# A change to a kernel

A Trainium2 kernel in raw Bass for eight cores. Each change is traced through the code before it is run; then its result is given, and at the end why.

## The inputs

From the reference program:

~~~python
kernel_name = 'mk_dlrm_tower_d1_rec_r8_9b49f5'
~~~

The reference program's inputs, by name, type and shape, before any split over the cores:

~~~text
dense_ctx: float32 [1024, 16]
ids: int32 [1024, 39]
tbl_0: float32 [1250, 16]
tbl_1: float32 [12500, 16]
tbl_2: float32 [1250, 16]
tbl_3: float32 [125000, 16]
tbl_4: float32 [12500, 16]
tbl_5: float32 [1000, 16]
tbl_6: float32 [12500, 16]
tbl_7: float32 [125000, 16]
tbl_8: float32 [1250, 16]
tbl_9: float32 [125000, 16]
tbl_10: float32 [1000, 16]
tbl_11: float32 [12500, 16]
tbl_12: float32 [1000, 16]
tbl_13: float32 [1250, 16]
tbl_14: float32 [125000, 16]
tbl_15: float32 [1250, 16]
tbl_16: float32 [12500, 16]
tbl_17: float32 [1000, 16]
tbl_18: float32 [125000, 16]
tbl_19: float32 [1250, 16]
tbl_20: float32 [1000, 16]
tbl_21: float32 [125000, 16]
tbl_22: float32 [125000, 16]
tbl_23: float32 [1000, 16]
tbl_24: float32 [125000, 16]
tbl_25: float32 [1000, 16]
tbl_26: float32 [12500, 16]
tbl_27: float32 [125000, 16]
tbl_28: float32 [125000, 16]
tbl_29: float32 [1000, 16]
tbl_30: float32 [12500, 16]
tbl_31: float32 [125000, 16]
tbl_32: float32 [1000, 16]
tbl_33: float32 [125000, 16]
tbl_34: float32 [12500, 16]
tbl_35: float32 [125000, 16]
tbl_36: float32 [12500, 16]
tbl_37: float32 [125000, 16]
tbl_38: float32 [1000, 16]
W_top1: float32 [400, 512]
b_top1: float32 [512]
W_top2: float32 [512, 256]
b_top2: float32 [256]
W_top3: float32 [256, 1]
L0_rec_f0: float32 [1521, 128]
L0_rec_f1: float32 [4992, 128]
L0_rec_f2: float32 [4992, 128]
~~~

## The kernel

This version passes the check below.

~~~python
from contextlib import ExitStack
import concourse.bass as bass
from concourse import mybir
ALU = mybir.AluOpType
ACT = mybir.ActivationFunctionType
AX = mybir.AxisListType
F32 = mybir.dt.float32
F32R = mybir.dt.float32r
I32 = mybir.dt.int32
CORES = 8
BATCH = 1024
ROWS = BATCH // CORES
P = 128
F = 39
D = 16
M = 128
CR = P // D
CHUNKS = ROWS // CR
BLOCKS = [[0], [1]] + [[c, c + 1] for c in range(2, CHUNKS - 2, 2)] + [[CHUNKS - 2], [CHUNKS - 1]]
NB = len(BLOCKS)
WIDEST = 2 * P
HID1, HID2 = 512, 256
H1T, H2T = HID1 // P, HID2 // P
SH = 3
L0 = 7
XP = F + 1
KR = SH * XP
COPIES = -(-(KR + SH * (L0 - 1)) // F)
PARTS = ((0, 3), (3, 6), (6, 7))
NP = len(PARTS)
FIELDS_AT_ONCE = {1: 13, 2: 8}
GATHERS = [-(-F // FIELDS_AT_ONCE[len(b)]) for b in BLOCKS]
GATHERS_BEFORE = 15
GATHERS_IN = [4, 3, 5, 5, 5, 5, 0, 0, 0, 0]
assert GATHERS_BEFORE + sum(GATHERS_IN) == sum(GATHERS) and len(GATHERS_IN) == NB
GATHER0 = [sum(GATHERS[:b]) for b in range(NB)]
ONCHIP = 2
IDS_FIRST = GATHER0[ONCHIP]
FG = FIELDS_AT_ONCE[1]
FU = 4
GROUPS = -(-F // FU)
UNITS = [(b, c, g) for b in range(NB) for g in range(GROUPS) for c in BLOCKS[b]]
UNIT0 = [sum(GROUPS * len(x) for x in BLOCKS[:b]) for b in range(NB)]
UR = 5
PR = 8
AR = 2
W1_PIECES = [(0, 8), (8, 16), (16, 24), (24, 32), (32, 36), (36, F)]
HALF = P // 2
HR = CR // 2
WARM_FIRST, WARM_SECOND = 10, 1
W1_BY_POOL = {12: (4, 5)}
LATE_FROM, LATE_AT_ONCE = 5, 3
def fields_of(g):
    return min(FU, F - FU * g)
ALONE = {0: (1, 3, 5, 6, 8), 1: (1, 3, 5, 7, 9), CHUNKS - 2: (3, 5, 7, 8, 9), CHUNKS - 1: (3, 5, 7, 8)}
def on_vector(c, g):
    if g == 0:
        return False
    if c in ALONE:
        return g in ALONE[c]
    return c % 2 == 0
VECTOR = [u for u in UNITS if on_vector(*u[1:])]
VECTOR_OF = {c: [u for u in VECTOR if u[1] == c] for c in range(CHUNKS)}
SUMMED = [c for c in range(CHUNKS) if VECTOR_OF[c]]
SEEDS = [u for u in UNITS if u[1] in SUMMED and u[2] == 0]
POOLED = [u for u in UNITS if u not in VECTOR and u not in SEEDS]
POOLED_OF = {c: [u for u in POOLED if u[1] == c] for c in range(CHUNKS)}
BY_POOL = [c for c in range(CHUNKS) if POOLED_OF[c]]
LAST = CHUNKS - 1
MIXED = [c for c in BY_POOL if c in SUMMED]
JOINED = [c for c in MIXED if c < 2]
FOLDED = [c for c in BY_POOL if c not in MIXED or c in JOINED]
BY_VECTOR = [c for c in SUMMED if c not in JOINED]
MERGE_GROUPS = (4,)
MERGED = {(b, c, g): (b, c, g + 1) for b in range(2, NB) for c in BLOCKS[b][1:] for g in MERGE_GROUPS}
SUMMANDS_OF = {c: [u for u in POOLED_OF[c] if u not in MERGED and u != UNITS[-1]] for c in range(CHUNKS)}
ADDED = [u for u in POOLED if u in SUMMANDS_OF[u[1]][1:]]
def weighed(u, fields=None):
    at = VECTOR.index(u)
    return sum(fields_of(v[2]) for v in VECTOR[:at]) + (fields_of(u[2]) if fields is None else fields)
def additions(u):
    mine = SUMMANDS_OF[u[1]]
    return ADDED.index(mine[1] if u == mine[0] else u) + 1
def merges(b):
    return [u for u in MERGED if u[0] == b]
def width(b):
    return P * len(BLOCKS[b])
def row0(b):
    return CR * BLOCKS[b][0]
def gather_rows(b, i):
    at = FIELDS_AT_ONCE[len(BLOCKS[b])]
    return min(at, F - at * i) * CR * len(BLOCKS[b])
PE_TURN, PE_G, PE_L0 = 1, 9.5, (5, 6, 8)
DVE_Z, DVE_M0, DVE_SUMS = (0, 0.5, 1.5), 8, 8.5
POOL_JOIN = 0
ACT_COLS, ACT_M0, ACT_G = 1, 7.5, (9.5, 9.5)
FIRST_TURN, FIRST_ROT, FIRST_M0, FIRST_DIAG = 1, 3, (8, 8), 6
FIRST_SPREAD, FIRST_COLS = 0, 1
FIRST_Z, FIRST_L0 = (3, 3, 4), (6, 7, 8)
W1_AFTER = {2: (3,)}
ACT_DIAG, MERGE_LATER = 6.5, 3
def place(b, tenths):
    return int(tenths * len(BLOCKS[b]) * GROUPS / 10)
def parts_at(b, tenths, first):
    return [t if b == 0 else place(b, t) for t in (first if b == 0 else tenths)]
def cin_tower(nc, a, out):
    with ExitStack() as ctx:
        def sb(name, shape, dt=F32):
            return ctx.enter_context(nc.sbuf_tensor(name, shape, dt))
        def ps(name, shape):
            return ctx.enter_context(nc.psum_tensor(name, shape, F32))
        def sem(name):
            return ctx.enter_context(nc.semaphore(name))
        w0 = sb("w0", [P, L0, M])
        w1_hi = sb("w1_hi", [P, F, M], F32R)
        w1_lo = sb("w1_lo", [P, F, M], F32R)
        w2 = sb("w2", [P, F, M])
        wt1 = sb("wt1", [P, 3, HID1])
        wt1_ctx = sb("wt1_ctx", [D, HID1])
        wt2 = sb("wt2", [P, H1T, HID2])
        wt3 = sb("wt3", [P, H2T])
        bt1 = sb("bt1", [P, H1T])
        bt2 = sb("bt2", [P, H2T])
        ident = sb("ident", [P, P])
        mask = sb("mask", [P, HR])
        warm = sb("warm", [P, 1])
        ids = sb("ids", [P, 2, sum(GATHERS)], I32)
        at_row = sb("at_row", [P, sum(GATHERS)], I32)
        emb = sb("emb", [P, sum(GATHERS), D])
        ctx_t = sb("ctx_t", [D, ROWS])
        row_sel = sb("row_sel", [P, CR])
        field_sel = sb("field_sel", [P, P // CR])
        e_x = sb("e_x", [P, F // FG, P])
        x_wrap = sb("x_wrap", [P, 4 * F])
        x_base = sb("x_base", [P, KR])
        base_sb = sb("base_sb", [P, P])
        x_rot = sb("x_rot", [P, 2, L0 + 1, WIDEST])
        z = sb("z", [P, L0, WIDEST])
        m0_hi = sb("m0_hi", [P, 2, WIDEST], F32R)
        m0_lo = sb("m0_lo", [P, 2, WIDEST], F32R)
        x_cols = sb("x_cols", [P, CHUNKS, F])
        prod = sb("prod", [P, PR, FU, M])
        acc_p = sb("acc_p", [P, AR, FU, M])
        half = sb("half", [P, 2, M])
        acc_v = sb("acc_v", [P, AR, FU, M])
        m1 = sb("m1", [P, CHUNKS, M])
        x_diag = sb("x_diag", [P, CHUNKS, F + 1, HR])
        g2 = sb("g2", [P, F + 1, ROWS])
        sums0 = sb("sums0", [P, ROWS])
        sums2 = sb("sums2", [P, ROWS])
        h1 = sb("h1", [P, H1T, ROWS])
        h2 = sb("h2", [P, H2T, ROWS])
        y = sb("y", [1, ROWS])
        w1_in = g2[:, 0:F]
        w0_swapped = prod[:, 0:2].rearrange("p a f m -> p (a f) m")[:, 0:L0]
        u_ps = ps("u_ps", [P, UR, FU * M])
        m0_ps = ps("m0_ps", [P, 512])
        g_ps = [ps("g_ps_low", [P, 512]), ps("g_ps_high", [P, 512])]
        x_dram = {b: nc.dram_tensor(f"x_block{b}", (COPIES * F, CR * len(BLOCKS[b]), D), F32, kind="Internal").ap()
                  for b in range(ONCHIP, NB)}
        s_ids_first = sem("s_ids_first")
        s_ids = sem("s_ids")
        s_at_row = sem("s_at_row")
        s_ident = sem("s_ident")
        s_warm = sem("s_warm")
        s_sel = sem("s_sel")
        s_e_x = sem("s_e_x")
        s_wrap = sem("s_wrap")
        s_rot = sem("s_rot")
        s_base_sb = sem("s_base_sb")
        s_gather = [sem(f"s_gather{col}") for col in range(sum(GATHERS))]
        s_stored = {b: sem(f"s_stored{b}") for b in range(ONCHIP, NB)}
        s_x = {b: sem(f"s_x{b}") for b in range(ONCHIP, NB)}
        s_x_rest = {b: sem(f"s_x_rest{b}") for b in range(ONCHIP, NB)}
        s_w0_in = sem("s_w0_in")
        s_masks = sem("s_masks")
        s_w1_in = [sem(f"s_w1_in{p}") for p in range(len(W1_PIECES))]
        s_w0 = sem("s_w0")
        s_w1_hi = sem("s_w1_hi")
        s_w1_lo = [sem(f"s_w1_lo{p}") for p in range(len(W1_PIECES))]
        s_mask_field = sem("s_mask_field")
        s_late = sem("s_late")
        s_turned = sem("s_turned")
        s_cols = sem("s_cols")
        s_z = sem("s_z")
        s_l0 = sem("s_l0")
        s_m0_hi = sem("s_m0_hi")
        s_m0_lo = sem("s_m0_lo")
        s_sums0 = sem("s_sums0")
        s_u = sem("s_u")
        s_acc = sem("s_acc")
        s_prod = sem("s_prod")
        s_add = sem("s_add")
        s_merged = sem("s_merged")
        s_half = sem("s_half")
        s_fold = sem("s_fold")
        s_seed = sem("s_seed")
        s_join = sem("s_join")
        s_last = sem("s_last")
        s_sum_half = sem("s_sum_half")
        s_sum = sem("s_sum")
        s_diag = sem("s_diag")
        s_g = sem("s_g")
        s_g2 = sem("s_g2")
        s_l2 = sem("s_l2")
        s_z2 = sem("s_z2")
        s_h1_ps = sem("s_h1_ps")
        s_h1_act = sem("s_h1_act")
        s_h2_act = sem("s_h2_act")
        s_h1 = sem("s_h1")
        s_h2_ps = sem("s_h2_ps")
        s_h2 = sem("s_h2")
        s_y_ps = sem("s_y_ps")
        s_y = sem("s_y")
        s_out = sem("s_out")
        LATE = [*((w2[:, lo:hi], a["w2"][:, lo:hi]) for lo, hi in W1_PIECES),
                (wt1[:], a["wt1"]), (wt1_ctx[:], a["wt1_ctx"]), (wt2[:], a["wt2"]),
                (wt3[:], a["wt3"]), (bt1[:], a["bt1"]), (bt2[:], a["bt2"]), (ctx_t[:], a["ctx"])]
        assert len(LATE) <= LATE_AT_ONCE * (NB - LATE_FROM)
        def load_w1(eng, p):
            lo, hi = W1_PIECES[p]
            half = (lo + hi + 1) // 2
            eng.dma_start(w1_in[:, lo:half], a["w1"][:, lo:half]).then_inc(s_w1_in[p], 16)
            eng.dma_start(w1_in[:, half:hi], a["w1"][:, half:hi]).then_inc(s_w1_in[p], 16)
        def load_w0(eng, dst, src):
            half = L0 // 2
            eng.dma_start(dst[0:KR, 0:half], src[:, 0:half]).then_inc(s_w0_in, 16)
            eng.dma_start(dst[0:KR, half:L0], src[:, half:L0]).then_inc(s_w0_in, 16)
        def h1_bank(m):
            return (u_ps[:, (len(UNITS) - UR + m) % UR] if m else m0_ps)[:, 0:ROWS]
        base_ps = m0_ps[:, 2 * P:3 * P]
        def rotated(k0, k1):
            j, at = (0, k0) if k1 <= 3 else (1, k0 - 3)
            return g_ps[j][:, P * at:P * (at + k1 - k0)].rearrange("p (k n) -> p k n", n=P)
        def wait_m1(eng, c):
            if c in BY_VECTOR:
                eng.wait_ge(s_sum, BY_VECTOR.index(c) + 1)
            else:
                eng.wait_ge(s_fold, FOLDED.index(c) + 1)
        def wait_bank(eng, i):
            u = UNITS[i]
            if on_vector(*u[1:]):
                eng.wait_ge(s_acc, weighed(u))
            elif u in SEEDS:
                eng.wait_ge(s_seed, SEEDS.index(u) + 1)
            else:
                eng.wait_ge(s_prod, POOLED.index(u) + 1)
        block = ctx.enter_context(nc.Block())
        @block.sync
        def _(sp):
            def store_x(b):
                rows, at = CR * len(BLOCKS[b]), FIELDS_AT_ONCE[len(BLOCKS[b])]
                for i in range(GATHERS[b]):
                    n, col = gather_rows(b, i), GATHER0[b] + i
                    sp.wait_ge(s_gather[col], 16)
                    sp.dma_start(bass.AP(x_dram[b].tensor, at * i * rows * D, [[D, n], [F * rows * D, COPIES], [1, D]]),
                                 emb[0:n, col, :].unsqueeze(1).broadcast_to([n, COPIES, D])).then_inc(s_stored[b], 16)
            def load_x(b):
                sp.wait_ge(s_stored[b], 16 * GATHERS[b])
                if b >= ONCHIP + 2:
                    sp.wait_ge(s_z, NP * (b - 1))
                    sp.wait_ge(s_turned, b - 1)
                n, slot = width(b), b % 2
                k1 = PARTS[0][1]
                for k, done in ((range(0, k1), s_x[b]), (None, s_x[b]), (range(k1, L0), s_x_rest[b])):
                    if k is None:
                        sp.dma_start(x_rot[0:KR, slot, L0, 0:n],
                                     bass.AP(x_dram[b].tensor, 0, [[0, SH], [n, XP], [1, n]])).then_inc(done, 16)
                    else:
                        sp.dma_start(x_rot[0:KR, slot, k.start:k.stop, 0:n],
                                     bass.AP(x_dram[b].tensor, SH * n * k.start, [[n, KR], [SH * n, len(k)], [1, n]]))\
                            .then_inc(done, 16)
            sp.dma_start(ids[:, :, 0:IDS_FIRST], a["ids"][:, :, 0:IDS_FIRST]).then_inc(s_ids_first, 16)
            sp.dma_start(ident[:], a["ident"]).then_inc(s_ident, 16)
            sp.dma_start(mask[:], a["mask"]).then_inc(s_masks, 16)
            sp.dma_start(ids[:, :, IDS_FIRST:], a["ids"][:, :, IDS_FIRST:]).then_inc(s_ids, 16)
            store_x(ONCHIP)
            for b in range(ONCHIP, NB):
                load_x(b)
                if b >= LATE_FROM:
                    for dst, src in LATE[LATE_AT_ONCE * (b - LATE_FROM):LATE_AT_ONCE * (b - LATE_FROM + 1)]:
                        sp.dma_start(dst, src).then_inc(s_late, 16)
                if b + 1 < NB:
                    store_x(b + 1)
            sp.wait_ge(s_y, 1)
            sp.dma_start(out, y[:]).then_inc(s_out, 16)
            sp.wait_ge(s_out, 16)
        @block.gpsimd
        def _(pool):
            def gather(b, i):
                n, col = gather_rows(b, i), GATHER0[b] + i
                nc.gpsimd.indirect_dma_start(
                    emb[0:n, col, :], None, a["tables"],
                    bass.IndirectOffsetOnAxis(ap=at_row[0:n, col:col + 1], axis=0)).then_inc(s_gather[col], 16)
            def add(u):
                b, c, g = u
                n, nth = fields_of(g), SUMMANDS_OF[c].index(u)
                place_in = BY_POOL.index(c)
                slot = place_in % AR
                pool.wait_ge(s_prod, POOLED.index(u) + 1)
                for merged in (v for v in MERGED if MERGED[v] == u):
                    pool.wait_ge(s_merged, list(MERGED).index(merged) + 1)
                if nth == 1:
                    if place_in >= AR:
                        old = BY_POOL[place_in - AR]
                        if old in FOLDED:
                            pool.wait_ge(s_half, FOLDED.index(old) + 1)
                        else:
                            pool.wait_ge(s_join, MIXED.index(old) + 1)
                    before = prod[:, POOLED.index(SUMMANDS_OF[c][0]) % PR, 0:n]
                else:
                    pool.wait_ge(s_add, additions(SUMMANDS_OF[c][nth - 1]))
                    before = acc_p[:, slot, 0:n]
                nc.gpsimd.tensor_tensor(acc_p[:, slot, 0:n], before, prod[:, POOLED.index(u) % PR, 0:n], ALU.add)\
                    .then_inc(s_add, 1)
            def fold(c):
                nth, slot = FOLDED.index(c), BY_POOL.index(c) % AR
                pool.wait_ge(s_add, additions(SUMMANDS_OF[c][-1]))
                if c in JOINED:
                    pool.wait_ge(s_acc, weighed(VECTOR_OF[c][-1]))
                    nc.gpsimd.tensor_tensor(acc_p[:, slot], acc_p[:, slot], acc_v[:, SUMMED.index(c) % AR], ALU.add)\
                        .then_inc(s_join, 1)
                    pool.wait_ge(s_join, MIXED.index(c) + 1)
                if nth > 0:
                    pool.wait_ge(s_fold, nth)
                nc.gpsimd.tensor_tensor(half[:], acc_p[:, slot, 0:2], acc_p[:, slot, 2:4], ALU.add).then_inc(s_half, 1)
                pool.wait_ge(s_half, nth + 1)
                nc.gpsimd.tensor_tensor(m1[:, c], half[:, 0], half[:, 1], ALU.add).then_inc(s_fold, 1)
            def w1_low(p):
                lo, hi = W1_PIECES[p]
                pool.wait_ge(s_w1_hi, p + 1)
                nc.gpsimd.tensor_tensor(w1_lo[:, lo:hi], w1_in[:, lo:hi], w1_hi[:, lo:hi].bitcast(F32),
                                        ALU.subtract).then_inc(s_w1_lo[p], 1)
            pool.wait_ge(s_ids_first, 16)
            nc.gpsimd.tensor_tensor(at_row[:, 0:IDS_FIRST], ids[:, 0, 0:IDS_FIRST], ids[:, 1, 0:IDS_FIRST], ALU.add)\
                .then_inc(s_at_row, 1)
            pool.wait_ge(s_at_row, 1)
            todo = [(b, i) for b in range(NB) for i in range(GATHERS[b])]
            for n in range(GATHERS_BEFORE):
                if n == IDS_FIRST:
                    pool.wait_ge(s_ids, 16)
                    nc.gpsimd.tensor_tensor(at_row[:, IDS_FIRST:], ids[:, 0, IDS_FIRST:], ids[:, 1, IDS_FIRST:], ALU.add)\
                        .then_inc(s_at_row, 1)
                    pool.wait_ge(s_at_row, 2)
                gather(*todo.pop(0))
                for p in W1_BY_POOL.get(n, ()):
                    w1_low(p)
            for b in range(NB):
                mine = [u for u in POOLED if u[0] == b]
                for n, u in enumerate(mine):
                    if u in ADDED:
                        add(u)
                    share = GATHERS_IN[b]
                    for _ in range(share * (n + 1) // len(mine) - share * n // len(mine)):
                        gather(*todo.pop(0))
                    if u[1] in FOLDED and u[1] not in JOINED and u == POOLED_OF[u[1]][-1]:
                        fold(u[1])
                    if b > 0 and n == POOL_JOIN:
                        for c in BLOCKS[b - 1]:
                            if c in JOINED:
                                fold(c)
            assert not todo
        @block.scalar
        def _(act):
            def copy(dst, src, **kw):
                return nc.scalar.activation(dst, src, ACT.Copy, **kw)
            def move_cols(b):
                n, c0 = len(BLOCKS[b]), BLOCKS[b][0]
                act.wait_ge(s_turned, b + 1)
                if b < ONCHIP:
                    act.wait_ge(s_wrap, 2 * b + 1)
                copy(x_cols[:, c0:c0 + n, :], m0_ps[:, 0:F * n].rearrange("p (c f) -> p c f", f=F)).then_inc(s_cols, 1)
            def copy_base(b):
                act.wait_ge(s_rot, 3 * b + 1)
                if b > 0:
                    act.wait_ge(s_z, NP * b)
                copy(base_sb[0:KR], base_ps[0:KR]).then_inc(s_base_sb, 1)
            def m0_high(b):
                act.wait_ge(s_l0, b + 1)
                if b >= 2:
                    act.wait_ge(s_u, UNIT0[b - 1])
                copy(m0_hi[:, b % 2, 0:width(b)], m0_ps[:, 0:width(b)]).then_inc(s_m0_hi, 1)
            def move_g(b, j):
                n = len(BLOCKS[b])
                act.wait_ge(s_g, 2 * b + j + 1)
                to = g2[:, :, row0(b):row0(b) + CR * n].rearrange("p f (c j r) -> p c j f r", j=2, r=HR)[:, :, j]
                copy(to, g_ps[j][:, 0:n * (F + 1) * HR].rearrange("p (c f r) -> p c f r", c=n, r=HR))\
                    .then_inc(s_g2, 1)
            def diagonal(b):
                cs = slice(BLOCKS[b][0], BLOCKS[b][-1] + 1)
                act.wait_ge(s_cols, b + 1)
                for r in range(HR):
                    copy(x_diag[:, cs, 0:F, r], x_cols[:, cs, :], scale=mask[:, r:r + 1]).then_inc(s_diag, 1)
            def weigh(u):
                b, c, g = u
                i = UNITS.index(u)
                act.wait_ge(s_cols, b + 1)
                if u in SEEDS:
                    nth = SEEDS.index(u)
                    to, done = acc_v[:, nth % AR], s_seed
                    if nth >= AR:
                        old = SUMMED[nth - AR]
                        if old in JOINED:
                            act.wait_ge(s_join, MIXED.index(old) + 1)
                        else:
                            act.wait_ge(s_sum, BY_VECTOR.index(old) + 1)
                else:
                    nth = POOLED.index(u)
                    to, done = prod[:, nth % PR], s_prod
                    if nth >= PR:
                        if POOLED[nth - PR] in MERGED:
                            act.wait_ge(s_merged, list(MERGED).index(POOLED[nth - PR]) + 1)
                        else:
                            act.wait_ge(s_add, additions(POOLED[nth - PR]))
                act.wait_ge(s_u, i + 1)
                for f in range(fields_of(g)):
                    last = copy(to[:, f], u_ps[:, i % UR, M * f:M * (f + 1)],
                                scale=x_cols[:, c, FU * g + f:FU * g + f + 1])
                last.then_inc(done, 1)
            def w1_high(p):
                lo, hi = W1_PIECES[p]
                act.wait_ge(s_w1_in[p], 32)
                copy(w1_hi[:, lo:hi], w1_in[:, lo:hi]).then_inc(s_w1_hi, 1)
            act.wait_ge(s_warm, 1)
            copy(warm[:], warm[:])
            act.wait_ge(s_ids_first, 16)
            load_w0(act, w0, a["w0"])
            load_w0(act, w0_swapped, a["w0_swapped"])
            load_w1(act, 0)
            for p in range(1, len(W1_PIECES)):
                load_w1(act, p)
            w1_high(0)
            move_cols(0)
            copy_base(0)
            w1_high(1)
            w1_high(2)
            m0_high(0)
            w1_high(3)
            act.wait_ge(s_masks, 16)
            for b in range(NB):
                for n, u in enumerate(x for x in UNITS if x[0] == b):
                    if b + 1 < NB:
                        if n == place(b, ACT_COLS):
                            move_cols(b + 1)
                        if b == 0 and n == FIRST_ROT:
                            copy_base(1)
                        if n == (place(b, ACT_M0) if b > 0 else FIRST_M0[0]):
                            m0_high(b + 1)
                    if n == (FIRST_DIAG if b == 0 else place(b, ACT_DIAG) if b + 1 < NB else 0):
                        diagonal(b)
                    for j in range(2):
                        if 0 < b < NB - 2 and n == place(b, ACT_G[j]):
                            move_g(b - 1, j)
                    if u not in VECTOR:
                        weigh(u)
                    if b == 0 and n == 1:
                        w1_high(4)
                        w1_high(5)
            for b in range(NB - 3, NB):
                for j in range(2 if b < NB - 1 else 1):
                    move_g(b, j)
            act.wait_ge(s_late, 16 * len(LATE))
            for m in range(1, H1T, 2):
                act.wait_ge(s_h1_ps, m + 1)
                nc.scalar.activation(h1[:, m], h1_bank(m), ACT.Relu, bias=bt1[:, m:m + 1]).then_inc(s_h1_act, 1)
            act.wait_ge(s_h2_ps, 2)
            nc.scalar.activation(h2[:, 1], g_ps[0][:, 0:ROWS], ACT.Relu, bias=bt2[:, 1:2]).then_inc(s_h2_act, 1)
        @block.vector
        def _(dve):
            def products(b, p):
                k0, k1 = PARTS[p]
                n, w = KR, width(b)
                if b < ONCHIP:
                    if p < 2:
                        dve.wait_ge(s_rot, 3 * b + p + 2)
                    if p == 0:
                        dve.wait_ge(s_base_sb, b + 1)
                    shifted, base = rotated(k0, k1)[0:n], base_sb[0:n].unsqueeze(1)
                else:
                    if p == 0:
                        dve.wait_ge(s_x[b], 32)
                    if p == 1:
                        dve.wait_ge(s_x_rest[b], 16)
                    shifted, base = x_rot[0:n, b % 2, k0:k1, 0:w], x_rot[0:n, b % 2, L0:L0 + 1, 0:w]
                if b > 0:
                    dve.wait_ge(s_l0, b)
                nc.vector.tensor_tensor(z[0:n, k0:k1, 0:w], shifted, base.broadcast_to([n, k1 - k0, w]), ALU.mult)\
                    .then_inc(s_z, 1)
            def selectors():
                dve.wait_ge(s_ident, 16)
                nc.vector.tensor_reduce(row_sel[:], ident[:].rearrange("p (f r) -> p r f", r=CR), AX.X, ALU.add)\
                    .then_inc(s_sel, 1)
                nc.vector.tensor_reduce(field_sel[:], ident[:].rearrange("p (f r) -> p f r", r=CR), AX.X, ALU.add)\
                    .then_inc(s_sel, 1)
            def spread_rows(b, i):
                n, col = gather_rows(b, i), GATHER0[b] + i
                dve.wait_ge(s_gather[col], 16)
                dve.wait_ge(s_sel, 2)
                if b > 0:
                    dve.wait_ge(s_turned, b)
                nc.vector.tensor_tensor(e_x[0:n, i].rearrange("p (r d) -> p r d", d=D),
                                        emb[0:n, col].unsqueeze(1).broadcast_to([n, CR, D]),
                                        row_sel[0:n].unsqueeze(2).broadcast_to([n, CR, D]), ALU.mult).then_inc(s_e_x, 1)
            def wrap_cols(b):
                dve.wait_ge(s_turned, b + 1)
                if b > 0:
                    dve.wait_ge(s_rot, 3 * b)
                nc.vector.tensor_copy(x_wrap[:].rearrange("p (w f) -> p w f", f=F),
                                      m0_ps[:, 0:F].unsqueeze(1).broadcast_to([P, 4, F])).then_inc(s_wrap, 1)
                dve.wait_ge(s_wrap, 2 * b + 1)
                nc.vector.tensor_copy(x_base[:].rearrange("p (s f) -> p s f", f=XP),
                                      x_wrap[:, 0:XP].unsqueeze(1).broadcast_to([P, SH, XP])).then_inc(s_wrap, 1)
            def m0_low(b):
                w = width(b)
                dve.wait_ge(s_m0_hi, b + 1)
                nc.vector.tensor_tensor(m0_lo[:, b % 2, 0:w], m0_ps[:, 0:w], m0_hi[:, b % 2, 0:w].bitcast(F32),
                                        ALU.subtract).then_inc(s_m0_lo, 1)
            def layer0_sums(b):
                nc.vector.tensor_reduce(sums0[:, row0(b):row0(b) + CR * len(BLOCKS[b])],
                                        m0_ps[:, 0:width(b)].rearrange("p (r d) -> p r d", d=D), AX.X, ALU.add)\
                    .then_inc(s_sums0, 1)
            def weigh(u):
                b, c, g = u
                i, slot = UNITS.index(u), SUMMED.index(c) % AR
                nth = VECTOR_OF[c].index(u)
                dve.wait_ge(s_cols, b + 1)
                if nth == 0:
                    dve.wait_ge(s_seed, SUMMED.index(c) + 1)
                dve.wait_ge(s_u, i + 1)
                for f in range(fields_of(g)):
                    acc = acc_v[:, slot, f]
                    if nth > 0:
                        dve.wait_ge(s_acc, weighed(VECTOR_OF[c][nth - 1], f + 1))
                    nc.vector.scalar_tensor_tensor(acc, u_ps[:, i % UR, M * f:M * (f + 1)],
                                                   x_cols[:, c, FU * g + f:FU * g + f + 1], acc, ALU.mult, ALU.add)\
                        .then_inc(s_acc, 1)
            def merge(u):
                one, other = POOLED.index(u), POOLED.index(MERGED[u])
                dve.wait_ge(s_prod, max(one, other) + 1)
                nc.vector.tensor_tensor(prod[:, other % PR], prod[:, one % PR], prod[:, other % PR], ALU.add)\
                    .then_inc(s_merged, 1)
            def join(c, upto):
                acc = acc_v[:, SUMMED.index(c) % AR]
                dve.wait_ge(s_acc, weighed(VECTOR_OF[c][upto - 1]))
                dve.wait_ge(s_add, additions(SUMMANDS_OF[c][-1]))
                nc.vector.tensor_tensor(acc, acc, acc_p[:, BY_POOL.index(c) % AR], ALU.add).then_inc(s_join, 1)
            def add_last():
                n, acc = fields_of(UNITS[-1][2]), acc_v[:, SUMMED.index(LAST) % AR]
                dve.wait_ge(s_acc, weighed(VECTOR_OF[LAST][-1]))
                dve.wait_ge(s_prod, len(POOLED))
                nc.vector.tensor_tensor(acc[:, 0:n], acc[:, 0:n], prod[:, (len(POOLED) - 1) % PR, 0:n], ALU.add)\
                    .then_inc(s_last, 1)
            def sum_up(c):
                nth, acc = BY_VECTOR.index(c), acc_v[:, SUMMED.index(c) % AR]
                if c in MIXED:
                    dve.wait_ge(s_join, MIXED.index(c) + 1)
                else:
                    dve.wait_ge(s_acc, weighed(VECTOR_OF[c][-1]))
                nc.vector.tensor_tensor(acc[:, 0:2], acc[:, 0:2], acc[:, 2:4], ALU.add).then_inc(s_sum_half, 1)
                dve.wait_ge(s_sum_half, nth + 1)
                nc.vector.tensor_tensor(m1[:, c], acc[:, 0], acc[:, 1], ALU.add).then_inc(s_sum, 1)
            def w1_low(p):
                lo, hi = W1_PIECES[p]
                dve.wait_ge(s_w1_hi, p + 1)
                nc.vector.tensor_tensor(w1_lo[:, lo:hi], w1_in[:, lo:hi], w1_hi[:, lo:hi].bitcast(F32),
                                        ALU.subtract).then_inc(s_w1_lo[p], 1)
            nc.vector.memset(warm[:], 0.0).then_inc(s_warm, 1)
            selectors()
            dve.wait_ge(s_masks, 16)
            nc.vector.tensor_copy(x_diag[:, :, F, :], mask[:].unsqueeze(1).broadcast_to([P, CHUNKS, HR]))\
                .then_inc(s_mask_field, 1)
            spread_rows(0, 0)
            dve.wait_ge(s_w0_in, 64)
            nc.vector.tensor_tensor(w0[0:KR], w0[0:KR], w0_swapped[0:KR], ALU.add).then_inc(s_w0, 1)
            spread_rows(0, 1)
            spread_rows(0, 2)
            wrap_cols(0)
            w1_low(0)
            for p in range(NP):
                products(0, p)
            w1_low(1)
            w1_low(2)
            m0_low(0)
            layer0_sums(0)
            for b in range(NB):
                for n, u in enumerate(x for x in UNITS if x[0] == b):
                    if b == 0 and n == FIRST_SPREAD:
                        for i in range(GATHERS[1]):
                            spread_rows(1, i)
                    if b == 0 and n == FIRST_COLS:
                        wrap_cols(1)
                    if b + 1 < NB:
                        for p in range(NP):
                            if n == parts_at(b, DVE_Z, FIRST_Z)[p]:
                                products(b + 1, p)
                        if n == (place(b, DVE_M0) if b > 0 else FIRST_M0[1]):
                            m0_low(b + 1)
                        if n == place(b, DVE_SUMS):
                            layer0_sums(b + 1)
                    for merged in merges(b):
                        if n == UNITS.index(MERGED[merged]) - UNIT0[b] + MERGE_LATER:
                            merge(merged)
                    if b == NB - 1 and n == 0:
                        for c in BLOCKS[b - 1]:
                            join(c, len(VECTOR_OF[c]))
                            sum_up(c)
                    for p in W1_AFTER.get(n, ()) if b == 0 else ():
                        w1_low(p)
                    if u in VECTOR:
                        weigh(u)
                        if u[1] in BY_VECTOR and u[1] not in MIXED and u == VECTOR_OF[u[1]][-1]:
                            sum_up(u[1])
            add_last()
            dve.wait_ge(s_last, 1)
            join(LAST, len(VECTOR_OF[LAST]))
            sum_up(LAST)
            dve.wait_ge(s_g, 2 * NB)
            nc.vector.tensor_copy(g2[:, :, row0(NB - 1) + HR:row0(NB - 1) + CR],
                                  g_ps[1][:, 0:(F + 1) * HR].rearrange("p (f r) -> p f r", r=HR)).then_inc(s_g2, 1)
            dve.wait_ge(s_l2, 1)
            nc.vector.tensor_copy(sums2[:], g_ps[0][:, 0:ROWS]).then_inc(s_z2, 1)
            dve.wait_ge(s_late, 16 * len(LATE))
            for m in range(0, H1T, 2):
                dve.wait_ge(s_h1_ps, m + 1)
                nc.vector.tensor_scalar(h1[:, m], h1_bank(m), bt1[:, m:m + 1], 0.0, ALU.add, ALU.max).then_inc(s_h1, 1)
            dve.wait_ge(s_h2_ps, 1)
            nc.vector.tensor_scalar(h2[:, 0], g_ps[1][:, 0:ROWS], bt2[:, 0:1], 0.0, ALU.add, ALU.max).then_inc(s_h2, 1)
            dve.wait_ge(s_y_ps, 1)
            nc.vector.tensor_copy(y[:], m0_ps[0:1, 0:ROWS]).then_inc(s_y, 1)
        @block.tensor
        def _(pe):
            def place_cols(b, i):
                n = gather_rows(b, i)
                pe.wait_ge(s_e_x, GATHER0[b] + i + 1)
                if b > 0 and i == 0:
                    pe.wait_ge(s_sums0, b)
                last = nc.tensor.matmul(m0_ps[:, FG * i:FG * (i + 1)], e_x[0:n, i], field_sel[0:n, 0:FG],
                                        start=True, stop=True)
                if i == GATHERS[b] - 1:
                    last.then_inc(s_turned, 1)
            def rotate_x(b):
                pe.wait_ge(s_wrap, 2 * b + 2)
                pe.wait_ge(s_cols, b + 1)
                if b > 0:
                    pe.wait_ge(s_z, NP * b)
                nc.tensor.transpose(base_ps[0:KR], x_base[:], ident[:]).then_inc(s_rot, 1)
                for k in range(L0):
                    last = nc.tensor.transpose(rotated(k, k + 1)[0:KR, 0], x_wrap[:, SH * k:SH * k + KR], ident[:])
                    if k in (2, L0 - 1):
                        last.then_inc(s_rot, 1)
            def turn_x(b):
                pe.wait_ge(s_x[b], 32)
                if b > 0:
                    pe.wait_ge(s_sums0, b)
                for k in range(len(BLOCKS[b])):
                    last = nc.tensor.transpose(m0_ps[:, F * k:F * (k + 1)],
                                               x_rot[0:F, b % 2, L0, P * k:P * (k + 1)], ident[0:F, 0:F])
                last.then_inc(s_turned, 1)
            def layer0(b, p):
                w = width(b)
                if p == 0:
                    pe.wait_ge(s_cols, b + 1)
                    pe.wait_ge(s_w0, 1)
                pe.wait_ge(s_z, NP * b + p + 1)
                for k in range(*PARTS[p]):
                    last = nc.tensor.matmul(m0_ps[:, 0:w], w0[0:KR, k], z[0:KR, k, 0:w],
                                            start=(k == 0), stop=(k == L0 - 1))
                if p == NP - 1:
                    last.then_inc(s_l0, 1)
            def inner_products(i):
                b, c, g = UNITS[i]
                if i == UNIT0[b]:
                    pe.wait_ge(s_m0_hi, b + 1)
                lo, hi = FU * g, FU * g + fields_of(g)
                if b == 0:
                    piece = next(p for p, (f0, f1) in enumerate(W1_PIECES) if hi <= f1)
                    pe.wait_ge(s_w1_lo[piece], 1)
                if i >= UR:
                    wait_bank(pe, i - UR)
                cols = slice(P * BLOCKS[b].index(c), P * (BLOCKS[b].index(c) + 1))
                m_hi, m_lo = m0_hi[:, b % 2, cols], m0_lo[:, b % 2, cols]
                w_hi = w1_hi[:, lo:hi].rearrange("p f m -> p (f m)")
                w_lo = w1_lo[:, lo:hi].rearrange("p f m -> p (f m)")
                bank = u_ps[:, i % UR, 0:(hi - lo) * M]
                nc.tensor.matmul(bank, m_hi, w_hi, start=True, stop=False)
                nc.tensor.matmul(bank, m_hi, w_lo, start=False, stop=False)
                if i == UNIT0[b]:
                    pe.wait_ge(s_m0_lo, b + 1)
                nc.tensor.matmul(bank, m_lo, w_hi, start=False, stop=True).then_inc(s_u, 1)
            def layer2_sums(b):
                pe.wait_ge(s_diag, HR * (b + 1))
                if b == 0:
                    pe.wait_ge(s_mask_field, 1)
                else:
                    pe.wait_ge(s_g2, 2 * b)
                for c in BLOCKS[b]:
                    wait_m1(pe, c)
                n = (F + 1) * HR
                for k, c in enumerate(BLOCKS[b]):
                    for j in range(2):
                        on = slice(HALF * j, HALF * (j + 1))
                        last = nc.tensor.matmul(g_ps[j][:, n * k:n * (k + 1)], m1[on, c],
                                                x_diag[on, c].rearrange("p f r -> p (f r)"), start=True, stop=True)
                        if c == BLOCKS[b][-1]:
                            last.then_inc(s_g, 1)
            def layer2():
                pe.wait_ge(s_g2, 2 * NB)
                pe.wait_ge(s_late, 16 * len(LATE))
                for f in range(F):
                    last = nc.tensor.matmul(g_ps[0][:, 0:ROWS], w2[:, f], g2[:, f], start=(f == 0), stop=(f == F - 1))
                last.then_inc(s_l2, 1)
            def hidden1(m, k, values, w):
                last = nc.tensor.matmul(h1_bank(m), w[:, P * m:P * (m + 1)], values, start=(k == 0), stop=(k == 3))
                if k == 3:
                    last.then_inc(s_h1_ps, 1)
            def hidden2():
                for k in range(H1T):
                    if k % 2 == 0:
                        pe.wait_ge(s_h1, k // 2 + 1)
                    else:
                        pe.wait_ge(s_h1_act, k // 2 + 1)
                    for m in range(H2T):
                        last = nc.tensor.matmul(g_ps[1 - m][:, 0:ROWS], wt2[:, k, P * m:P * (m + 1)], h1[:, k],
                                                start=(k == 0), stop=(k == H1T - 1))
                        if k == H1T - 1:
                            last.then_inc(s_h2_ps, 1)
            def output():
                for k, half_done in enumerate((s_h2, s_h2_act)):
                    pe.wait_ge(half_done, 1)
                    last = nc.tensor.matmul(m0_ps[0:1, 0:ROWS], wt3[:, k:k + 1], h2[:, k],
                                            start=(k == 0), stop=(k == H2T - 1))
                last.then_inc(s_y_ps, 1)
            def keep_warm(n, bank, numbers):
                for _ in range(n):
                    nc.tensor.matmul(bank, ident[:], numbers, start=True, stop=True)
            pe.wait_ge(s_ident, 16)
            keep_warm(WARM_FIRST, u_ps[:, UR - 1, 0:P], ident[:])
            for i in range(GATHERS[0]):
                place_cols(0, i)
            rotate_x(0)
            for p in range(NP):
                layer0(0, p)
            keep_warm(WARM_SECOND, u_ps[:, UR - 1, 0:P], ident[:])
            for b in range(NB):
                for n in range(GROUPS * len(BLOCKS[b])):
                    if b + 1 < NB:
                        if b > 0 and n == place(b, PE_TURN):
                            turn_x(b + 1)
                        if b == 0 and n == FIRST_TURN:
                            for i in range(GATHERS[1]):
                                place_cols(1, i)
                        if b == 0 and n == FIRST_ROT:
                            rotate_x(1)
                        for p in range(NP):
                            if n == parts_at(b, PE_L0, FIRST_L0)[p]:
                                layer0(b + 1, p)
                    if 0 < b < NB - 2 and n == place(b, PE_G):
                        layer2_sums(b - 1)
                    inner_products(UNIT0[b] + n)
            layer2_sums(NB - 3)
            pe.wait_ge(s_late, 16 * len(LATE))
            pe.wait_ge(s_sums0, NB)
            for m in range(H1T):
                if m > 0:
                    wait_bank(pe, len(UNITS) - UR + m)
                hidden1(m, 0, sums0[:], wt1[:, 0])
            layer2_sums(NB - 2)
            for m in range(H1T):
                hidden1(m, 1, ctx_t[:], wt1_ctx)
            layer2_sums(NB - 1)
            layer2()
            for m in range(H1T):
                hidden1(m, 2, g2[:, F], wt1[:, 1])
            pe.wait_ge(s_z2, 1)
            for m in range(H1T):
                hidden1(m, 3, sums2[:], wt1[:, 2])
            hidden2()
            output()
def kernel(**inputs):
    import numpy as np
    import concourse.bacc as bacc
    from concourse.bass_utils import run_bass_kernel_spmd
    x = {k: np.asarray(v) for k, v in inputs.items()}
    tables = [x[f"tbl_{f}"] for f in range(F)]
    first_row = np.cumsum([0] + [len(t) for t in tables[:-1]]).astype(np.int32)
    fields = np.zeros((P, sum(GATHERS)), np.int64)
    rows = np.zeros((P, sum(GATHERS)), np.int64)
    for b in range(NB):
        n, at = CR * len(BLOCKS[b]), FIELDS_AT_ONCE[len(BLOCKS[b])]
        for i in range(GATHERS[b]):
            p = np.arange(gather_rows(b, i))
            fields[p, GATHER0[b] + i] = at * i + p // n
            rows[p, GATHER0[b] + i] = row0(b) + p % n
    f0 = x["L0_rec_f0"].reshape(F, F, M)
    field = np.arange(F)
    w0 = np.zeros((KR, L0, M), f0.dtype)
    w0_swapped = np.zeros((KR, L0, M), f0.dtype)
    for k in range(L0):
        for s in range(SH):
            other, on = (field + s + SH * k) % F, XP * s + field
            if s + SH * k <= F // 2:
                w0[on, k] = f0[field, other]
            if 0 < s + SH * k <= F // 2:
                w0_swapped[on, k] = f0[other, field]
    p = np.arange(P)
    shared = {
        "tables": np.concatenate(tables, axis=0),
        "w0": w0, "w0_swapped": w0_swapped,
        "w1": x["L0_rec_f1"].reshape(F, M, M).transpose(1, 0, 2),
        "w2": x["L0_rec_f2"].reshape(F, M, M).transpose(1, 0, 2),
        "wt1": x["W_top1"][:3 * M].reshape(3, M, HID1).transpose(1, 0, 2),
        "wt1_ctx": x["W_top1"][3 * M:],
        "wt2": x["W_top2"].reshape(H1T, P, HID2).transpose(1, 0, 2),
        "wt3": x["W_top3"].reshape(H2T, P).T,
        "bt1": x["b_top1"].reshape(H1T, P).T,
        "bt2": x["b_top2"].reshape(H2T, P).T,
        "ident": np.eye(P, dtype=np.float32),
        "mask": (p[:, None] // D % HR == np.arange(HR)[None, :]).astype(np.float32),
    }
    shared = {k: np.ascontiguousarray(v) for k, v in shared.items()}
    per_core = []
    for core in range(CORES):
        mine = slice(ROWS * core, ROWS * (core + 1))
        own = {"ids": np.stack([x["ids"][mine][rows, fields], first_row[fields]], axis=1),
               "ctx": np.ascontiguousarray(x["dense_ctx"][mine].T)}
        per_core.append({f"in_{k}": v for k, v in {**shared, **own}.items()})
    nc = bacc.Bacc("TRN2", target_bir_lowering=False, num_devices=CORES)
    args = {k[3:]: nc.dram_tensor(k, v.shape, mybir.dt.from_np(v.dtype), kind="ExternalInput").ap()
            for k, v in per_core[0].items()}
    out = nc.dram_tensor("out", (ROWS, 1), F32, kind="ExternalOutput").ap()
    cin_tower(nc, args, out.rearrange("r o -> o r"))
    r = run_bass_kernel_spmd(nc, per_core, core_ids=list(range(CORES)))
    return np.concatenate([r.results[core]["out"] for core in range(CORES)], axis=0)
~~~

## The check

Each version is built for the chip and then run in the instruction-level simulator with its race detector on. The run must end, and the outputs must be finite and agree with the reference within bounds. A version can fail by a data race, a semaphore race, a deadlock, NaN or inf, wrong values, a read of memory that it has not written, or a refusal by the build. The simulator fills memory that was never written with NaN and refuses most reads of bytes that still belong to an earlier tile.

## Change 1, to the kernel above

~~~diff
--- before.py
+++ after.py
@@ -274,6 +274,9 @@
             sp.dma_start(ident[:], a["ident"]).then_inc(s_ident, 16)
             sp.dma_start(mask[:], a["mask"]).then_inc(s_masks, 16)
             sp.dma_start(ids[:, :, IDS_FIRST:], a["ids"][:, :, IDS_FIRST:]).then_inc(s_ids, 16)
+            sp.wait_ge(s_w0_in, 64)
+            for p in range(1, len(W1_PIECES)):
+                load_w1(sp, p)
             store_x(ONCHIP)
             for b in range(ONCHIP, NB):
                 load_x(b)
@@ -426,9 +429,8 @@
             act.wait_ge(s_ids_first, 16)
             load_w0(act, w0, a["w0"])
             load_w0(act, w0_swapped, a["w0_swapped"])
+            act.wait_ge(s_w0_in, 32)
             load_w1(act, 0)
-            for p in range(1, len(W1_PIECES)):
-                load_w1(act, p)
             w1_high(0)
             move_cols(0)
             copy_base(0)
~~~

### Trace

1. The hunks, in order.
   - Hunk 1 (`block.sync`): after the second `ids` load and before `store_x(ONCHIP)`, adds `sp.wait_ge(s_w0_in, 64)` and `load_w1(sp, p)` for p = 1..5. It touches `w1_in` (fields 8..38 of `g2`), `s_w0_in` and `s_w1_in[1..5]`.
   - Hunk 2 (`block.scalar`): adds `act.wait_ge(s_w0_in, 32)` before `load_w1(act, 0)` and removes the loop that loaded pieces 1..5. It touches `s_w0_in`, `s_w1_in` and `w1_in`.

2. Hunk 1, count of `s_w1_in`. Each `load_w1` makes two DMAs of 16 on `s_w1_in[p]`. For p=1, lo=8, hi=16 and half=12: fields 8..11 and 12..15. For p=3, 24..27 and 28..31. For p=5, lo=36, hi=39 and half=38: 36..37 and 38. Every semaphore ends at 32, and `act.wait_ge(s_w1_in[p], 32)` asks for all of it. Pieces 1..5 are now loaded once, by SP; piece 0 once, by ACT. No piece is lost or doubled.

3. Hunk 1, can SP block for ever? `sp.wait_ge(s_w0_in, 64)` needs the four DMAs of two `load_w0` calls. ACT issues them after `act.wait_ge(s_warm, 1)`, met by the Vector memset, and `act.wait_ge(s_ids_first, 16)`, met by SP's first DMA, issued before the new wait. Both `load_w0` calls also precede ACT's own new wait. No cycle: 4 × 16 = 64 arrives. Everything SP owed to others at that point (`ident`, `mask`, `ids`) has been issued already.

4. Hunk 1, the delayed work. `store_x(2)` waits for gathers, and `load_x(2)` follows it. Pool's 15 early gathers include p = 4, 5 of `w1_low` after n = 12, which wait for `s_w1_hi` ≥ 5 and 6. ACT reaches `w1_high(4)` and `(5)` after unit n = 1 of block 0, needing SP's loads, which need only w0. The ACT path there uses `s_turned`, `s_cols`, `s_u` and `s_base_sb`, fed by the first gathers and by `w1_low(0)`. None of these waits on `store_x`. No deadlock.

5. Hunk 1, memory. `w1_in = g2[:, 0:F]`. Does moving the loads to SP leave a writer of `g2` unordered? The first other writer is `move_g(0, j)` on ACT, which ACT reaches after all six `w1_high` waits, so the DMA writes have landed by then. The `w1_low` readers come before inner products that wait on `s_w1_lo[piece]`, and layer 2 for block 0 follows those. `w0_swapped` lies in `prod`, not `g2`, and the new loads do not touch it. The data side closes.

6. Hunk 2, the partial wait. The increments of `s_w0_in` are `load_w0(act, w0, ...)`: indices 0..2 and 3..6 on the second axis of `w0`, then `load_w0(act, w0_swapped, ...)`: the same two halves. Each adds 16, all four are issued back to back with no wait between them, and the wait that follows is `act.wait_ge(s_w0_in, 32)`. Which increments meet 32? If read as "w0 is in", DMAs 1 and 2 must do it. The Trainium skill (DMA: Bandwidth & Descriptors) states that completion is not FIFO per issuing engine, and that with DMAs in flight on one semaphore a wait can pass on a later DMA's early engine completions. So 1 and 3, or 2 and 4, or partial counts of all four, can reach 32. Nothing orders the last 32 of increments after this wait.

7. Does any data rest on that wait? `load_w1(act, 0)` writes `w1_in[:, 0:8]`, disjoint from `w0` and `prod`. The Vector reader of w0 uses `dve.wait_ge(s_w0_in, 64)`, the full count. So the wait is only pacing: no wrong value or data race follows. It is still a wait that different increments can satisfy, with the remaining ones unordered against it, which is what a semaphore race is.

8. Do other waits share that shape? SP's and Vector's waits at 64 are full counts of four DMAs. `s_x[b]` at 32 is the total of its two; `s_stored[b]`, `s_late` and `s_w1_in[p]` are totals; `s_ids_first` and `s_ids` are kept apart, as is each gather's own `s_gather[col]`. The only DMA wait short of the total issued is the new 32.

9. Weighing. Loads, aliases and progress hold on every schedule. The one fault is `act.wait_ge(s_w0_in, 32)` with 64 in flight, present on any schedule since the four DMAs are issued before it. The forecast is that the race detector reports a semaphore race on `s_w0_in`, early in the run, before any output is compared.

Verdict before the run: it fails with a semaphore race (chance of passing: 12 in 100).

### Result

The version failed with a semaphore race.

~~~text
SemaphoreRace: Activation (I-576) waits for semaphore $176 s_w0_in >= 32, which can be met by Activation (I-571) (incremented it to 16), Activation (I-572) (incremented it to 32) and also by Activation (I-573) (incremented it to 48), Activation (I-574) (incremented it to 64): on hardware the wait may pass after either.
~~~

## Trying a fix

Step 6 found this: I-571 to I-574 are the four `load_w0` DMAs taking `s_w0_in` to 16, 32, 48 and 64, and I-576 is ACT's wait at 32. Nothing orders the last two increments, so the wait has to ask for the full 64.

~~~diff
--- before.py
+++ after.py
@@ -430,5 +430,5 @@
             load_w0(act, w0, a["w0"])
             load_w0(act, w0_swapped, a["w0_swapped"])
-            act.wait_ge(s_w0_in, 32)
+            act.wait_ge(s_w0_in, 64)
             load_w1(act, 0)
             w1_high(0)
~~~

Only all four DMAs can supply 64, the count that SP and Vector already ask for. ACT issues them before its wait, so no cycle arises, and piece 0 of `w1` is still paced behind `w0`. `s_w1_in` still totals 32 per piece. The remaining risk is a fault in the loads moved to SP that the first report hid; their waits and the alias with `g2` appear covered. Chance of passing: 94 in 100.

The patched version passed the check.

The run confirms that a wait for all 64 passes the check; the patched version was not run on a chip. The patch cures the fault but adds order: piece 0 now also waits for the `w0_swapped` pair, giving up that overlap. "has to ask for the full 64" is too strong: a separate semaphore for the swapped pair, or the wait at 32 placed between the two `load_w0` calls, would also close it.

## Why change 1 failed

A wait for a count on a semaphore shared by several DMAs in flight needs each of their increments to be counted by it, or to be ordered after the wait or after the increments it counts. The Trainium skill (DMA: Bandwidth & Descriptors) gives the DMA side: completion is not FIFO per issuing engine, and DMAs in flight that share a semaphore fill each other's counts. Before the change, these lines were safe because the kernel waited on `s_w0_in` only at the full count.

On a chip the early pass is real, yet nothing reads data on its strength: `load_w1(act, 0)` writes `w1_in`, apart from `w0` and `prod`, and Vector waited for all 64. By the code only pacing would vary (not run).

The trace in hindsight. Step 6 decided it: a threshold below what had been issued, tied to the rule on completion order. Step 7 rightly separated the missing data hazard from the semaphore fault, and step 8's search of the printed DMA waits left that threshold as the only one below its total. Recounted: 4 × 16 = 64 on `s_w0_in`, 2 × 16 = 32 on each `s_w1_in[p]`, and piece bounds 8, 12, 16 and 36, 38, 39 hold.

Step 4's list is loose: ACT signals `s_base_sb` and does not wait on it, the path also waits on `s_rot`, `s_wrap` and `s_l0`, ACT needs SP's loads already at `w1_high(1)`, and those loads need all 64 of `s_w0_in`, so the `w0_swapped` pair as well as `w0`. The finding of no deadlock is unaffected.

The failing run shows that the checker objects even where the wait only paces. The claim of steps 3 and 4 that SP's wait makes no deadlock is borne out by the patched version, which keeps that wait at 64 and the loads on SP behind it.

To carry over. When a wait is added on a semaphore shared by several DMAs in flight, compare its threshold with the total of every increment that is not ordered after the wait or after the increments it counts. Below that total, other DMAs can meet it. Wait for the total, issue the other DMAs after the wait, or, to keep the overlap, give the awaited group its own semaphore.
